# A change to a kernel

A Trainium2 kernel in raw Bass. Each change is traced through the code before it is run; then its result is given, and at the end why.

## The inputs

From the reference program:

~~~python
kernel_name = 'mk_conv_preact_d4_conv_nchw128_r4_c3ca42'
~~~

The reference program's inputs, by name, type and shape:

~~~text
x: float32 [4, 32, 16, 16]
L0_conv_w1: float32 [8, 32]
L0_conv_b1: float32 [8]
L0_conv_bn_gamma: float32 [8]
L0_conv_bn_beta: float32 [8]
L0_conv_bn_mean: float32 [8]
L0_conv_bn_var: float32 [8]
L0_conv_w2: float32 [49, 8]
L0_conv_b2: float32 [49]
L1_conv_conv1_w: float32 [32, 32, 3, 3]
L1_conv_conv1_b: float32 [32]
L1_conv_bn1_g: float32 [32]
L1_conv_bn1_b: float32 [32]
L1_conv_bn1_m: float32 [32]
L1_conv_bn1_v: float32 [32]
L1_conv_off_w: float32 [18, 32, 3, 3]
L1_conv_off_b: float32 [18]
L1_conv_dconv_w: float32 [32, 32, 3, 3]
L1_conv_dconv_b: float32 [32]
L1_conv_bn2_g: float32 [32]
L1_conv_bn2_b: float32 [32]
L1_conv_bn2_m: float32 [32]
L1_conv_bn2_v: float32 [32]
L2_conv_w_d: float32 [5, 32, 32, 1, 9]
L2_conv_w_u: float32 [5, 32, 32, 1, 9]
L2_conv_w_r: float32 [5, 32, 32, 9, 1]
L2_conv_w_l: float32 [5, 32, 32, 9, 1]
L3_conv_gn_weight: float32 [32]
L3_conv_gn_bias: float32 [32]
L3_conv_w1: float32 [64, 32]
L3_conv_b1: float32 [64]
L3_conv_w2: float32 [32, 64]
L3_conv_b2: float32 [32]
~~~

## The kernel

This version passes the check below. Parts that the changes do not touch are left out, as marked.

~~~python
from contextlib import ExitStack
import concourse.bass as bass
from concourse import mybir
F32 = mybir.dt.float32
BF16 = mybir.dt.bfloat16
ALU = mybir.AluOpType
ACT = mybir.ActivationFunctionType
AX = mybir.AxisListType
B, C, H, W = 4, 32, 16, 16
P = B * C
HW = H * W
Q = 32
RANK = 8
K7 = 7
FILTERS = RANK + 1
HALO7 = 8 + K7 - 1
ROWS7 = 11
UNITS7 = 5
HID_BANKS = (1, 2, 0, 1)
TAPS = 9
PAD = H + 2
OFFS = 2 * TAPS * B
NB = 3
STEPS = 20
LANE = 4 * H
DOTS = 4
ROUND = 12582912.0
KNN = 9
LINE = 96
LINES = 3
G = LINES * B
PARTS3 = 3 * KNN * B
SPAN = LINE * LINES
VAR, GAMMA, BIAS, MEAN, BETA = (NB * i for i in range(5))
W1R = 5 * NB
GN_W, GN_B, FFN_B2, FFN_B1, EPS, OFF_B = (W1R + RANK * B + i for i in range(6))
NPAR = OFF_B + OFFS
C_AVG, C_PAIR, C_NORM, C_DOTS = 0, P, 2 * P, 2 * P + B
C_BASE = C_DOTS + DOTS * DOTS * B
C_IOTA = C_BASE + 2 * OFFS
NCST = C_IOTA + 16
CB_EYE, CB_NEG, CB_COUNT, CB_TAP, CB_ONE = 0, LINE, 2 * LINE, 2 * LINE + KNN * B, 2 * LINE + KNN * (B + G)
NCB = CB_ONE + LINE
W_OFF, W_DEF = 0, TAPS * OFFS
NW1 = W_DEF + TAPS * P
WARM = (9, 23, 12, 14, 9, 4)
IMAGE_SHARE = {"vector": (0, 7), "scalar": (7, 11), "gpsimd": (11, 12)}
HAT_GROUPS = ((0, 1), (1, 3), (3, 6), (6, 9))
POOL_UNITS = {(0, 1), (1, 1), (5, 1), (7, 1)}
ABS_AT = (1, 3)
VECTOR_DRAINS = {19, 27, 33, 35}
BAND_LOAD = 10
DOUBLE_AFTER = (21, 25, 29)
BORDERS = 6
SPREAD3 = ((3, 0), (7, 8), (4, 2), (5, 4), (6, 6))
DOTS_FIRST = 2
HALVES = (slice(0, P), slice(P, HW))
H_BANKS, Y_BANKS = ((0, 2), (4, 5)), (3, 6)
def pieces(step):
    r = H // 2 ** (5 - step % 5)
    if step // 5 % 2:
        r = (H - r) % H
    return [(r, 0, H - r)] + ([(0, H - r, r)] if r else [])
def updates(steps):
    return sum(len(pieces(n)) for n in range(steps))
def build(nc, x_d, par_d, ident_d, taps_d, wconv_d, wa_d, wb_d, wc_d, cst_d, sel_d, sel0_d, cb_d, out_d):
    with ExitStack() as ctx:
        def sb(name, shape, dt=F32):
            return ctx.enter_context(nc.sbuf_tensor(name, shape, dt))
        def sem(name):
            return ctx.enter_context(nc.semaphore(name))
        def view(ap, *dims):
            return bass.AP(ap.tensor, ap.offset, [list(ap.ap[0])] + [list(d) for d in dims])
        ps = ctx.enter_context(nc.psum_tensor("ps", [P, 8, 512], F32))
        par = sb("par", [P, NPAR])
        ident = sb("ident", [P, P])
        cst = sb("cst", [P, NCST])
        sel = sb("sel", [PARTS3, KNN * P], BF16)
        cb = sb("cb", [P, NCB], BF16)
        taps7 = sb("taps7", [P, FILTERS, HALO7, W])
        sel0 = sb("sel0", [3 * Q, RANK * P], BF16)
        zeros = sb("zeros", [P, 512], BF16)
        wa = sb("wa", [P, NW1])
        wconv = sb("wconv", [3 * C, 3 * C])
        wband = sb("wband", [P, STEPS, 12, C])
        wc = sb("wc", [P, 4 * P])
        bnstd = sb("bnstd", [P, NB])
        bnscale = sb("bnscale", [P, NB])
        bnrec = sb("bnrec", [P, NB])
        bnshift = sb("bnshift", [P, NB])
        bnt = sb("bnt", [P, NB])
        x0 = sb("x0", [P, HW])
        x1 = sb("x1", [P, HW])
        x2 = sb("x2", [P, HW])
        x3 = sb("x3", [P, HW])
        st6 = sb("st6", [P, 5, 6])
        mv = sb("mv", [P, 5, 2])
        std = sb("std", [P, 5])
        rstd = sb("rstd", [P, 5])
        g0 = sb("g0", [P, HW])
        g0t = sb("g0t", [P, 2, P])
        f0 = sb("f0", [Q, HW])
# ... lines 103 to 105 left out
        prod3 = sb("prod3", [P, 2 * UNITS7, HW])
        prod0 = prod3[:, :, :].rearrange("p (u r) n -> p u r n", r=2)
        part0 = sb("part0", [P, 8, HW])
        g1x = sb("g1x", [3 * C, B, PAD * W])
        g1 = sb("g1", [P, HW])
        a1x = sb("a1x", [P, 3, PAD * W])
        base = sb("base", [P, 2, OFFS])
        base0 = sb("base0", [P, 2, 2 * B, 16])
        pos = sb("pos", [P, 2, OFFS])
        hats = sb("hats", [P, 2, TAPS, 2 * B, 16])
        mixed = sb("mixed", [P, 2, TAPS * P])
        st = sb("st", [P, 2, 2, B, HW])
        s = sb("s", [P, 2, 2, B, HW])
        r1 = sb("r1", [P, HW])
        g2 = sb("g2", [P, HW])
        yt = sb("yt", [P, B, LANE])
        ytb = sb("ytb", [P, B, LANE])
        t3 = sb("t3", [P, HW])
        g3p = sb("g3p", [P, PAD * PAD])
        avp = sb("avp", [P, PAD, PAD])
        maps = sb("maps", [P, 1 + DOTS, PAD * PAD])
        norms0 = sb("norms0", [B, SPAN + 2 * PAD + 2])
        dots0 = sb("dots0", [DOTS * B, SPAN + 2 * PAD + 2])
        lap = sb("lap", [P, 3, HW])
        df = sb("df", [P, 2, HW])
        mm = sb("mm", [P, 4])
        kn = sb("kn", [P, SPAN], BF16)
        nn = sb("nn", [LINE, KNN, G])
        nc_ = sb("nc_", [LINE, KNN, G])
        pr = sb("pr", [LINE, KNN, G])
        rec = sb("rec", [LINE, KNN, G])
        sim = sb("sim", [LINE, KNN, G])
        ex = sb("ex", [LINE, KNN, G])
        above = sb("above", [LINE, KNN - 1, KNN, G], BF16)
        wts = sb("wts", [LINE, KNN, G])
        den = sb("den", [LINE, G])
        rden = sb("rden", [LINE, G])
        wf = sb("wf", [LINE, KNN, G])
        wrest = sb("wrest", [LINE, KNN, G])
        wparts = sb("wparts", [LINE, LINES, 3, KNN * B], BF16)
        wrows = sb("wrows", [PARTS3, SPAN], BF16)
        sum3 = sb("sum3", [P, 3, HW])
        gn = sb("gn", [P, 12])
        gnout = sb("gnout", [P, HW])
        enh = sb("enh", [P, HW])
        hff = sb("hff", [P, 2, HW])
        xe = sb("xe", [P, HW])
        y = sb("y", [P, HW])
        x_loaded, par_loaded, ident_loaded = sem("x_loaded"), sem("par_loaded"), sem("ident_loaded")
        taps_loaded, late_taps_loaded, sel0_loaded = sem("taps_loaded"), sem("late_taps_loaded"), sem("sel0_loaded")
        wa_loaded, band_loaded = sem("wa_loaded"), (sem("band_loaded"), sem("late_band_loaded"))
        cst_loaded, wc_loaded, stored = sem("cst_loaded"), sem("wc_loaded"), sem("stored")
        v_step, a_step, g_step = sem("v_step"), sem("a_step"), sem("g_step")
        bn_std, zeros_ready = sem("bn_std"), sem("zeros_ready")
        bn_ready, borders_zeroed = sem("bn_ready"), sem("borders_zeroed")
        var_ready, std_ready = sem("var_ready"), sem("std_ready")
        g0_ready, g0_turned, g0t_ready = sem("g0_ready"), sem("g0_turned"), sem("g0t_ready")
        f_done, f_ready, fparts_ready = sem("f_done"), sem("f_ready"), sem("fparts_ready")
        hid_done, hid_ready, filt_done = sem("hid_done"), sem("hid_ready"), sem("filt_done")
        prod0_ready, fold0_ready, sum0_ready = sem("prod0_ready"), sem("fold0_ready"), sem("sum0_ready")
        g1_ready, g1_laid = sem("g1_ready"), sem("g1_laid")
        conv_done, a1_ready = sem("conv_done"), sem("a1_ready")
        a1_left, a1_right, off_done = sem("a1_left"), sem("a1_right"), sem("off_done")
        base_ready = sem("base_ready")
        mixed_done, mixed_ready = sem("mixed_done"), sem("mixed_ready")
        pos_ready, own_dist_ready, dist_ready = sem("pos_ready"), sem("own_dist_ready"), sem("dist_ready")
        absd_ready, hats_ready = sem("absd_ready"), sem("hats_ready")
        prod_v, prod_g = sem("prod_v"), sem("prod_g")
        turned, drained_a, drained_v = sem("turned"), sem("drained_a"), sem("drained_v")
        sampled, r1_ready = sem("sampled"), sem("r1_ready")
        g2_ready = sem("g2_ready")
        y_laid = (sem("pair0_laid"), sem("pair1_laid"))
        z_done, band_doubled = sem("z_done"), sem("band_doubled")
        pair_updated = (sem("pair0_updated"), sem("pair1_updated"))
        t_laid = sem("t_laid")
        g3_ready, g3p_ready, sq_ready, map_v, map_g = (
            sem("g3_ready"), sem("g3p_ready"), sem("sq_ready"), sem("map_v"), sem("map_g"))
        avg_done, av_ready, lap_ready = sem("avg_done"), sem("av_ready"), sem("lap_ready")
        norms_done, norms0_ready, norms_turned = sem("norms_done"), sem("norms0_ready"), sem("norms_turned")
        dots_done, dots0_ready, dots_turned = sem("dots_done"), sem("dots0_ready"), sem("dots_turned")
        mm_ready, df_ready = sem("mm_ready"), sem("df_ready")
        nc_ready, pr_ready, rec_ready = sem("nc_ready"), sem("pr_ready"), sem("rec_ready")
        kn_ready, above_ready, rank_done = sem("kn_ready"), sem("above_ready"), sem("rank_done")
        nn_ready, sim_ready, ex_ready = sem("nn_ready"), sem("sim_ready"), sem("ex_ready")
        gn_in, gn_paired, gn_std = sem("gn_in"), sem("gn_paired"), sem("gn_std")
        gn_ready, gnout_ready = sem("gn_ready"), sem("gnout_ready")
        wparts_ready, wparts_turned = sem("wparts_ready"), sem("wparts_turned")
        wrows_ready, wb_done, p3_ready = sem("wrows_ready"), sem("wb_done"), sem("p3_ready")
        s3_ready, acc3_done = sem("s3_ready"), sem("acc3_done")
        enh_ready, h_done, h_a, h_v = sem("enh_ready"), sem("h_done"), sem("h_a"), sem("h_v")
        ffn_done, xe_ready, y_ready = sem("ffn_done"), sem("xe_ready"), sem("y_ready")
        def group_of(k):
            return next(c for c, (k0, k1) in enumerate(HAT_GROUPS) if k0 <= k < k1)
        def hat_group(c):
            k0, k1 = HAT_GROUPS[c]
            return view(hats[:, 0, k0, 0, 0:1], (TAPS * 8 * 16, 2), (16, 8 * (k1 - k0)), (1, 16))
        def distances(c):
            k0, k1 = HAT_GROUPS[c]
            return (view(pos[:, 0, 8 * k0:8 * k0 + 1], (OFFS, 2), (1, 8 * (k1 - k0)), (0, 16)),
                    view(cst[:, C_IOTA:C_IOTA + 1], (0, 2), (0, 8 * (k1 - k0)), (1, 16)))
        def flat_group(c):
            k0, k1 = HAT_GROUPS[c]
            return view(hats[:, 0, k0, 0, 0:1], (TAPS * 8 * 16, 2), (1, 128 * (k1 - k0)))
        def inner(padded):
            return padded[:, 1:1 + H, 1:1 + W]
        def rows(flat):
            return flat.rearrange("p (h w) -> p h w", w=W)
        g3v = g3p[:, :].rearrange("p (h w) -> p h w", w=PAD)
        def to_columns(b, j):
            return (view(g2[Q * b:Q * b + Q, j:j + 1], (4, 4), (W, H)),
                    view(yt[Q * j:Q * j + Q, b, 0:1], (H, 4), (1, H)))
        def to_rows(pair, j, i):
            return (view(yt[Q * j:Q * j + Q, 2 * pair, i:i + 1], (LANE, 2), (H, 4), (4, 4)),
                    view(ytb[Q * i:Q * i + Q, 2 * pair, j:j + 1], (LANE, 2), (4, 4), (W, 4)))
        def to_image(b, i):
            return (view(ytb[Q * i:Q * i + Q, b, 0:1], (W, 4), (1, W)),
                    view(t3[Q * b:Q * b + Q, W * i:W * i + 1], (4 * W, 4), (1, W)))
        def to_taps(b, dx):
            frm, to = max(dx - 1, 0), max(1 - dx, 0)
            n = W - abs(dx - 1)
            return (rows(g1[Q * b:Q * b + Q, :])[:, :, frm:frm + n],
                    rows(g1x[C * dx:C * dx + C, b, W:W + HW])[:, :, to:to + n])
        def images(engine):
            share = IMAGE_SHARE[engine]
            return [(n // 3, n % 3) for n in range(*share)]
        def moves(pair, engine):
            share = {"vector": (0, 4), "scalar": (4, 7), "gpsimd": (7, 8)}[engine]
            return [(2 * pair + n // 4, n % 4) for n in range(*share)]
        def turns(pair, engine):
            share = {"vector": (0, 9), "scalar": (9, 14), "gpsimd": (14, 16)}[engine]
            return [(pair, n // 4, n % 4) for n in range(*share)]
        block = ctx.enter_context(nc.Block())
        @block.sync
        def _(sp):
            sp.dma_start(x0[:, :], x_d).then_inc(x_loaded, 16)
            sp.dma_start(par[:, :], par_d).then_inc(par_loaded, 16)
            sp.dma_start(ident[:, :], ident_d).then_inc(ident_loaded, 16)
            sp.dma_start(taps7[:, 0:4, :, :], taps_d[:, 0:4, :, :]).then_inc(taps_loaded, 16)
            sp.dma_start(sel0[:, :], sel0_d).then_inc(sel0_loaded, 16)
            sp.dma_start(taps7[:, 4:FILTERS, :, :], taps_d[:, 4:FILTERS, :, :]).then_inc(late_taps_loaded, 16)
            sp.dma_start(cst[:, :], cst_d).then_inc(cst_loaded, 16)
            sp.dma_start(wconv[:, :], wconv_d).then_inc(wa_loaded, 16)
            sp.dma_start(wa[:, 0:W_DEF], wa_d[:, 0:W_DEF]).then_inc(wa_loaded, 16)
            sp.dma_start(wa[:, W_DEF:NW1], wa_d[:, W_DEF:NW1]).then_inc(wa_loaded, 16)
            for n in range(0, STEPS, BAND_LOAD):
                sp.dma_start(wband[:, n:n + BAND_LOAD, :, :], wb_d[:, n:n + BAND_LOAD, :, :]).then_inc(band_loaded[n // BAND_LOAD], 16)
            sp.dma_start(wc[:, :], wc_d).then_inc(wc_loaded, 16)
            sp.dma_start(sel[:, :], sel_d).then_inc(wc_loaded, 16)
            sp.dma_start(cb[:, :], cb_d).then_inc(wc_loaded, 16)
            for n, pixels in enumerate(HALVES):
                sp.wait_ge(y_ready, n + 1)
                sp.dma_start(out_d[:, pixels], y[:, pixels]).then_inc(stored, 16)
            sp.wait_ge(stored, 32)
        @block.gpsimd
        def _(g):
            own = [0]
            def step(ins):
                own[0] += 1
                ins.then_inc(g_step, 1)
                g.wait_ge(g_step, own[0])
            g.memset(a1x[:, :, :], 0.0).then_inc(borders_zeroed, 1)
            g.memset(avp[:, :, :], 0.0).then_inc(borders_zeroed, 1)
            g.memset(kn[:, :], 1.0).then_inc(borders_zeroed, 1)
            g.memset(norms0[:, :], 0.0).then_inc(borders_zeroed, 1)
            g.memset(dots0[:, :], 0.0).then_inc(borders_zeroed, 1)
            g.wait_ge(prod0_ready, 1)
            step(g.tensor_tensor(part0[:, 1, :], part0[:, 0, :], prod0[:, 0, 0, :], ALU.add))
            g.wait_ge(prod0_ready, 2)
            step(g.tensor_tensor(part0[:, 2, :], part0[:, 1, :], prod0[:, 1, 0, :], ALU.add))
            step(g.tensor_tensor(part0[:, 3, :], part0[:, 2, :], prod0[:, 1, 1, :], ALU.add))
            g.wait_ge(fold0_ready, 1)
            g.tensor_tensor(part0[:, 5, :], part0[:, 3, :], part0[:, 4, :], ALU.add).then_inc(sum0_ready, 1)
            g.wait_ge(borders_zeroed, BORDERS)
            g.wait_ge(g1_ready, 1)
            for b, dx in images("gpsimd"):
                src, dst = to_taps(b, dx)
                g.tensor_copy(dst, src).then_inc(g1_laid, 1)
            g.wait_ge(g1_laid, 3 * B)
            g.wait_ge(cst_loaded, 16)
            g.wait_ge(par_loaded, 16)
            step(g.tensor_tensor(base[:, :, :], cst[:, C_BASE:C_BASE + 2 * OFFS].rearrange("p (a b) -> p a b", a=2),
                                 view(par[:, OFF_B:OFF_B + 1], (0, 2), (1, OFFS)), ALU.add))
            g.tensor_tensor(base0[:, :, :, :], view(base[:, 0, 0:1], (OFFS, 2), (1, 2 * B), (0, 16)),
                            view(cst[:, C_IOTA:C_IOTA + 1], (0, 2), (0, 2 * B), (1, 16)),
                            ALU.subtract).then_inc(base_ready, 1)
            g.wait_ge(pos_ready, 1)
            def distance(c):
                dist, grid = distances(c)
                g.tensor_tensor(hat_group(c), dist, grid, ALU.subtract).then_inc(dist_ready, 1)
            def multiply(k, half):
                g.wait_ge(hats_ready, group_of(k) + 1)
                if k >= 2:
                    g.wait_ge(turned, 4 * (k - 1))
                g.tensor_tensor(
                    st[:, k % 2, half, :, :].rearrange("p b (y x) -> p b y x", x=W),
                    view(hats[:, half, k, 0, 0:1], (16, B), (1, H), (0, W)),
                    view(hats[:, half, k, B, 0:1], (16, B), (0, H), (1, W)), ALU.mult).then_inc(prod_g, 1)
            distance(1)
            units = sorted(POOL_UNITS)
            multiply(*units[0])
            multiply(*units[1])
            distance(3)
            for k, half in units[2:]:
                multiply(k, half)
            g.wait_ge(g2_ready, 1)
            for pair in range(2):
                for b, j in moves(pair, "gpsimd"):
                    src, dst = to_columns(b, j)
                    g.tensor_copy(dst, src).then_inc(y_laid[pair], 1)
            for pair in range(2):
                g.wait_ge(pair_updated[pair], updates(STEPS // 2))
                for turn in turns(pair, "gpsimd"):
                    src, dst = to_rows(*turn)
                    g.tensor_copy(dst, src).then_inc(y_laid[pair], 1)
            for pair in range(2):
                g.wait_ge(pair_updated[pair], updates(STEPS))
                for b, i in moves(pair, "gpsimd"):
                    src, dst = to_image(b, i)
                    g.tensor_copy(dst, src).then_inc(t_laid, 1)
            g.wait_ge(g3_ready, 1)
            g.wait_ge(g3p_ready, 3)
            g.tensor_tensor(maps[:, 4, 0:305], g3p[:, 0:305], g3p[:, 19:324], ALU.mult).then_inc(map_g, 1)
            g.wait_ge(av_ready, 1)
            g.tensor_tensor(rows(lap[:, 1, :]), avp[:, 1:1 + H, 0:W], avp[:, 1:1 + H, 2:2 + W],
                            ALU.add).then_inc(lap_ready, 1)
            g.wait_ge(gn_ready, 1)
            g.tensor_scalar(rows(gnout[:, :]), g3v[:, 1:1 + H, 1:1 + W], gn[:, 3:4], par[:, GN_B:GN_B + 1],
                            ALU.mult, ALU.add).then_inc(gnout_ready, 1)
            g.wait_ge(df_ready, 1)
            step(g.tensor_scalar(df[:, 1, :], df[:, 0, :], 7.0, ROUND, ALU.mult, ALU.add))
            g.tensor_scalar(view(kn[:, 0:1], (PAD, H), (1, W)), rows(df[:, 1, :]), ROUND - 1.0, float(KNN),
                            ALU.subtract, ALU.min).then_inc(kn_ready, 1)
            g.wait_ge(gnout_ready, 1)
            g.wait_ge(p3_ready, 2)
            g.tensor_tensor(sum3[:, 0, :], prod3[:, 8, :], gnout[:, :], ALU.add).then_inc(s3_ready, 1)
            g.wait_ge(enh_ready, 2)
            g.tensor_tensor(xe[:, :], enh[:, :], x3[:, :], ALU.add).then_inc(xe_ready, 1)
        @block.scalar
        def _(a):
            def norm_std(n):
                a.wait_ge(var_ready, n + 1)
                a.activation(std[:, n:n + 1], mv[:, n, 1:2], ACT.Sqrt,
                             bias=par[:, EPS:EPS + 1]).then_inc(std_ready, 1)
            a.wait_ge(zeros_ready, 1)
            a.activation(std[:, 4:5], zeros[:, 0:1], ACT.Sqrt).then_inc(a_step, 1)
            a.wait_ge(par_loaded, 16)
            norm_std(0)
            a.activation(bnstd[:, :], par[:, VAR:VAR + NB], ACT.Sqrt,
                         bias=par[:, EPS:EPS + 1]).then_inc(bn_std, 1)
            a.wait_ge(bn_ready, 1)
            a.wait_ge(f_done, 1)
            a.activation(f0[:, :], ps[0:Q, 0, 0:HW], ACT.Relu, bias=bnshift[0:Q, 0:1],
                         scale=bnscale[0:Q, 0:1]).then_inc(f_ready, 1)
            a.activation(fparts[0:Q, :], ps[0:Q, 0, 0:HW], ACT.Relu, bias=bnshift[0:Q, 0:1],
                         scale=bnscale[0:Q, 0:1]).then_inc(f_ready, 1)
            for i in range(4):
                a.wait_ge(hid_done, i + 1)
                a.activation(hid[:, 2 * i:2 * i + 2, :].rearrange("p r n -> p (r n)"), ps[:, HID_BANKS[i], :],
                             ACT.Copy).then_inc(hid_ready, 1)
            norm_std(1)
            a.wait_ge(borders_zeroed, BORDERS)
            a.wait_ge(g1_ready, 1)
            for b, dx in images("scalar"):
                src, dst = to_taps(b, dx)
                a.activation(dst, src, ACT.Copy).then_inc(g1_laid, 1)
            a.wait_ge(conv_done, 1)
            a.activation(a1x[:, 1, W:W + HW], ps[:, 0, 0:HW], ACT.Relu, bias=bnshift[:, 1:2],
                         scale=bnscale[:, 1:2]).then_inc(a1_ready, 1)
            a.wait_ge(a1_ready, 1)
            a.activation(rows(a1x[:, 2, W:W + HW])[:, :, 0:W - 1], rows(a1x[:, 1, W:W + HW])[:, :, 1:W],
                         ACT.Copy).then_inc(a1_left, 1)
            def mixed_out(n):
                a.wait_ge(mixed_done, n + 1)
                a.activation(mixed[:, n // 3, 384 * (n % 3):384 * (n % 3) + 384], ps[:, 1 + n, 0:384],
                             ACT.Copy).then_inc(mixed_ready, 1)
            def hat(c):
                a.wait_ge(absd_ready, c + 1)
                a.activation(flat_group(c), flat_group(c), ACT.Relu, bias=1.0).then_inc(hats_ready, 1)
            def double_band(n):
                a.wait_ge(band_loaded[n // BAND_LOAD], 16)
                a.mul(wband[:, n, :, :], wband[:, n, :, :], 2.0).then_inc(band_doubled, 1)
            mixed_out(0)
            hat(0)
            mixed_out(1)
            mixed_out(2)
            hat(1)
            for n in range(3, 6):
                mixed_out(n)
            for e in range(4 * TAPS):
                if e == 4:
                    hat(2)
                if e == 12:
                    hat(3)
                if e in VECTOR_DRAINS:
                    continue
                k, kb, pair = e // 4, e // 2 % 2, e % 2
                a.wait_ge(turned, e + 1)
                if k >= 2:
                    a.wait_ge(sampled, 2 * (k - 2) + kb + 1)
                a.activation(s[:, k % 2, kb, 2 * pair:2 * pair + 2, :], ps[:, 1 + e % 6, :],
                             ACT.Copy).then_inc(drained_a, 1)
                if e in DOUBLE_AFTER:
                    double_band(DOUBLE_AFTER.index(e))
            a.wait_ge(sampled, 2 * TAPS)
            a.activation(r1[:, :], ps[:, 0, 0:HW], ACT.Relu, bias=bnshift[:, 2:3],
                         scale=bnscale[:, 2:3]).then_inc(r1_ready, 1)
            norm_std(2)
            a.wait_ge(g2_ready, 1)
            for pair in range(2):
                for b, j in moves(pair, "scalar"):
                    src, dst = to_columns(b, j)
                    a.activation(dst, src, ACT.Copy).then_inc(y_laid[pair], 1)
            for n in range(len(DOUBLE_AFTER), STEPS):
                double_band(n)
            for pair in range(2):
                a.wait_ge(pair_updated[pair], updates(STEPS // 2))
                for turn in turns(pair, "scalar"):
                    src, dst = to_rows(*turn)
                    a.activation(dst, src, ACT.Copy).then_inc(y_laid[pair], 1)
            for pair in range(2):
                a.wait_ge(pair_updated[pair], updates(STEPS))
                for b, i in moves(pair, "scalar"):
                    src, dst = to_image(b, i)
                    a.activation(dst, src, ACT.Copy).then_inc(t_laid, 1)
            norm_std(3)
            a.wait_ge(g3_ready, 1)
            a.wait_ge(g3p_ready, 3)
            a.activation(maps[:, 0, :], g3p[:, :], ACT.Square).then_inc(sq_ready, 1)
            a.wait_ge(avg_done, 1)
            a.activation(inner(avp), rows(ps[:, 0, 0:HW]), ACT.Copy).then_inc(av_ready, 1)
            a.wait_ge(norms_done, 1)
            a.activation(norms0[:, 0:PAD * PAD], ps[0:B, 7, 0:PAD * PAD], ACT.Copy).then_inc(norms0_ready, 1)
            a.wait_ge(gn_paired, 1)
            a.activation(gn[:, 1:2], ps[:, 5, 0:1], ACT.Sqrt, bias=par[:, EPS:EPS + 1]).then_inc(gn_std, 1)
# ... lines 440 to 442 left out
            a.wait_ge(dots_done, 1)
            a.activation(dots0[:, 0:PAD * PAD], ps[0:DOTS * B, 1, 0:PAD * PAD], ACT.Copy).then_inc(dots0_ready, 1)
            a.wait_ge(sim_ready, 3)
            a.activation(ex[:, :, :], sim[:, :, :], ACT.Exp).then_inc(ex_ready, 1)
            a.wait_ge(wparts_turned, 1)
            a.activation(wrows[:, :], ps[0:PARTS3, 0, 0:SPAN], ACT.Copy).then_inc(wrows_ready, 1)
            for n, pixels in enumerate(HALVES):
                a.wait_ge(h_done, 2 * n + 1)
# ... lines 451 to 453 left out
        def _(v):
            own = [0]
            def step(ins):
                own[0] += 1
                ins.then_inc(v_step, 1)
                v.wait_ge(v_step, own[0])
            def stats(n, image):
                step(v.bn_stats(st6[:, n, :], image))
                v.bn_aggr(mv[:, n, :], st6[:, n, :]).then_inc(var_ready, 1)
            def rstd_of(n):
                v.wait_ge(std_ready, n + 1)
                step(v.reciprocal(rstd[:, n:n + 1], std[:, n:n + 1]))
            def normed(n, out, image, signal):
                v.wait_ge(var_ready, n + 1)
                rstd_of(n)
                v.tensor_scalar(out, image, mv[:, n, 0:1], rstd[:, n:n + 1], ALU.subtract,
                                ALU.mult).then_inc(signal, 1)
            v.memset(zeros[:, :], 0.0).then_inc(zeros_ready, 1)
            v.memset(g1x[:, :, :], 0.0).then_inc(borders_zeroed, 1)
            v.wait_ge(x_loaded, 16)
# ... lines 474 to 520 left out
            v.wait_ge(off_done, 1)
            v.wait_ge(base_ready, 1)
            v.tensor_tensor(hat_group(0), view(ps[:, 7, 0:1], (OFFS, 2), (1, 2 * B), (0, 16)),
                            base0[:, :, :, :], ALU.add).then_inc(own_dist_ready, 1)
            v.tensor_tensor(pos[:, :, :], ps[:, 7, 0:2 * OFFS].rearrange("p (a b) -> p a b", a=2),
                            base[:, :, :], ALU.add).then_inc(pos_ready, 1)
            def minus_abs(c):
                if c in (0, 2):
                    v.wait_ge(own_dist_ready, c // 2 + 1)
                else:
                    v.wait_ge(dist_ready, c // 2 + 1)
                v.scalar_tensor_tensor(out=flat_group(c), in0=flat_group(c), scalar=-1.0, in1=flat_group(c),
                                       op0=ALU.mult, op1=ALU.min).then_inc(absd_ready, 1)
            def drain(e):
                k, kb, pair = e // 4, e // 2 % 2, e % 2
                v.wait_ge(turned, e + 1)
                if k >= 2:
                    v.wait_ge(sampled, 2 * (k - 2) + kb + 1)
                v.tensor_copy(s[:, k % 2, kb, 2 * pair:2 * pair + 2, :],
                              ps[:, 1 + e % 6, :].rearrange("p (a b) -> p a b", a=2)).then_inc(drained_v, 1)
            minus_abs(0)
            minus_abs(1)
            for k in range(TAPS):
                for half in range(2):
                    if (k, half) in POOL_UNITS:
# ... lines 546 to 562 left out
            for e in sorted(VECTOR_DRAINS):
                if e // 4 == TAPS - 1:
                    drain(e)
            v.wait_ge(r1_ready, 1)
# ... lines 567 to 570 left out
            for pair in range(2):
                for b, j in moves(pair, "vector"):
                    src, dst = to_columns(b, j)
                    v.tensor_copy(dst, src).then_inc(y_laid[pair], 1)
            for n in range(STEPS):
                tens = yt if n < STEPS // 2 else ytb
                for pair in range(2):
                    v.wait_ge(z_done, 2 * n + pair + 1)
                    for frm, to, count in pieces(n):
                        lanes = view(tens[:, 2 * pair, to:to + 1], (H, 8), (1, count))
                        v.scalar_tensor_tensor(out=lanes, in0=view(ps[:, pair, frm:frm + 1], (H, 8), (1, count)),
                                               scalar=0.0, in1=lanes, op0=ALU.max,
                                               op1=ALU.add).then_inc(pair_updated[pair], 1)
                    if n == STEPS // 2 - 1:
                        v.wait_ge(pair_updated[pair], updates(STEPS // 2))
                        for turn in turns(pair, "vector"):
                            src, dst = to_rows(*turn)
                            v.tensor_copy(dst, src).then_inc(y_laid[pair], 1)
                    if n == STEPS - 1:
                        v.wait_ge(pair_updated[pair], updates(STEPS))
                        for b, i in moves(pair, "vector"):
                            src, dst = to_image(b, i)
# ... lines 593 to 658 left out
            every = view(rden[:, 0:1], (0, KNN), (B, LINES), (1, B))
            def part(n):
                return view(wparts[:, 0, n, 0:1], (B, KNN), (PARTS3, LINES), (1, B))
            v.tensor_tensor(wf[:, :, :].rearrange(four, b=B), wts[:, :, :].rearrange(four, b=B), every,
                            ALU.mult).then_inc(v_step, 1)
            own[0] += 1
            step(v.tensor_tensor(part(0), wts[:, :, :].rearrange(four, b=B), every, ALU.mult))
            step(v.tensor_tensor(wrest[:, :, :].rearrange(four, b=B), wf[:, :, :].rearrange(four, b=B), part(0),
                                 ALU.subtract))
            step(v.tensor_copy(part(1), wrest[:, :, :].rearrange(four, b=B)))
            v.tensor_tensor(part(2), wrest[:, :, :].rearrange(four, b=B), part(1),
                            ALU.subtract).then_inc(wparts_ready, 1)
            at = [k // 3 * PAD + k % 3 for k in range(KNN)]
# ... lines 672 to 698 left out
        def _(t):
            def keep_warm(count, bank):
                for _ in range(count):
                    t.matmul(ps[:, bank, :], zeros[:, 0:P], zeros[:, :], start=True, stop=True)
            t.wait_ge(zeros_ready, 1)
            keep_warm(WARM[0], 7)
            t.wait_ge(ident_loaded, 16)
# ... lines 706 to 712 left out
            def filters(i):
                n = 2 if i < UNITS7 - 1 else 1
                out = ps[:, 3 + i, 0:n * HW].rearrange("p (r y x) -> p r y x", r=n, x=W)
                for half in range(2):
                    lo = 3 if half == 0 else 0
                    y0 = 0 if half == 0 else H - ROWS7
                    last = t.matmul(out[:, :, y0:y0 + ROWS7, :], g0t[:, half, :],
                                    taps7[:, 2 * i:2 * i + n, lo:lo + ROWS7, :],
                                    start=(half == 0), stop=(half == 1), skip_group_check=True)
                last.then_inc(filt_done, 1)
            def spread(i):
                if i == 3:
                    t.wait_ge(hid_ready, 1)
                for j in range(2):
                    r = 2 * i + j
                    last = t.matmul(ps[:, HID_BANKS[i], HW * j:HW * j + HW], sel0[:, P * r:P * r + P], fparts[:, :],
                                    start=True, stop=True)
                last.then_inc(hid_done, 1)
# ... lines 731 to 744 left out
            keep_warm(WARM[1], 1)
            t.wait_ge(wa_loaded, 48)
            t.wait_ge(g1_laid, 3 * B)
            for dy in range(3):
                for b in range(B):
                    last = t.matmul(ps[Q * b:Q * b + Q, 0, 0:HW], wconv[:, C * dy:C * dy + C],
                                    g1x[:, b, W * dy:W * dy + HW], start=(dy == 0), stop=(dy == 2))
            last.then_inc(conv_done, 1)
            t.wait_ge(a1_ready, 1)
            for dx in (1, 0, 2):
# ... lines 755 to 758 left out
                for dy in range(3):
                    col = W_OFF + OFFS * (3 * dy + dx)
                    for half in range(2):
                        at = (8 * half + dy) * W
                        for low in (0, 64):
                            last = t.matmul(ps[low:low + 64, 7, OFFS * half:OFFS * half + OFFS],
                                            a1x[:, dx, at + low:at + low + 64], wa[:, col:col + OFFS],
                                            start=(dx == 1 and dy == half == 0),
                                            stop=(dx == 2 and dy == 2), skip_group_check=True)
            last.then_inc(off_done, 1)
            def mix(n):
                half, c = n // 3, n % 3
                at = W + P * half
                t.matmul(ps[:, 1 + n, 0:384], a1x[:, 1, at:at + P],
                         wa[:, W_DEF + 384 * c:W_DEF + 384 * c + 384], start=True, stop=True).then_inc(mixed_done, 1)
            for n in range(6):
                mix(n)
            def drained(e):
                v_count = sum(d <= e for d in VECTOR_DRAINS)
                if e in VECTOR_DRAINS:
                    t.wait_ge(drained_v, v_count)
                else:
                    t.wait_ge(drained_a, e + 1 - v_count)
            def products_of(k, half):
                done = [(i, h) for i in range(k + 1) for h in range(2) if (i, h) <= (k, half)]
                pool = sum(u in POOL_UNITS for u in done)
                if (k, half) in POOL_UNITS:
                    t.wait_ge(prod_g, pool)
                else:
                    t.wait_ge(prod_v, len(done) - pool)
            def turn_hats(k, kb, pair, halves):
                e = 4 * k + 2 * kb + pair
                for i in range(2):
                    for half in halves:
                        last = t.transpose(ps[:, 1 + e % 6, HW * i + P * half:HW * i + P * half + P],
                                           st[:, k % 2, half, 2 * pair + i, P * kb:P * kb + P], ident[:, :])
                if 1 in halves:
                    last.then_inc(turned, 1)
            def sample(k):
                for kb in range(2):
                    for pair in range(2):
                        drained(4 * k + 2 * kb + pair)
                    for b in range(B):
                        col = TAPS * C * b + C * k
                        last = t.matmul(ps[Q * b:Q * b + Q, 0, 0:HW], mixed[:, kb, col:col + C],
                                        s[:, k % 2, kb, b, :], start=(k == 0 and kb == 0),
                                        stop=(k == TAPS - 1 and kb == 1))
                    last.then_inc(sampled, 1)
            t.wait_ge(mixed_ready, 4)
            for half in range(2):
                products_of(0, half)
                for kb in range(2):
                    for pair in range(2):
                        turn_hats(0, kb, pair, (half,))
            for k in range(1, TAPS):
                products_of(k, 0)
                products_of(k, 1)
# ... lines 816 to 823 left out
                sample(k - 1)
            sample(TAPS - 1)
            t.wait_ge(r1_ready, 1)
            keep_warm(WARM[2], 7)
            for n in range(STEPS):
                tens = yt if n < STEPS // 2 else ytb
                t.wait_ge(band_doubled, n + 1)
                for pair in range(2):
                    if n % (STEPS // 2) == 0:
                        t.wait_ge(y_laid[pair], 8 if n == 0 else 8 + 16)
                    else:
                        t.wait_ge(pair_updated[pair], updates(n))
                    for d in (0, -1, 1):
                        frm, to, count = max(d, 0), max(-d, 0), 4 - abs(d)
                        for low in (0, 64):
                            at = 4 * (1 - d) + low // Q
                            last = t.matmul(
                                ps[low:low + 64, pair, 0:2 * LANE].rearrange(
                                    "p (b n) -> p b n", b=2)[:, :, H * to:H * (to + count)],
                                wband[:, n, at:at + 2, :].rearrange("p a c -> p (a c)"),
                                tens[:, 2 * pair:2 * pair + 2, H * frm:H * (frm + count)],
                                start=(d == 0), stop=(d == 1), skip_group_check=True)
# ... lines 846 to 853 left out
            def dots(m):
                t.wait_ge(*((map_v, m + 1) if m < 3 else (map_g, 1)))
                off = (1, PAD - 1, PAD, PAD + 1)[m]
                return t.matmul(ps[0:DOTS * B, 1, 0:324 - off],
                                cst[:, C_DOTS + DOTS * B * m:C_DOTS + DOTS * B * (m + 1)],
                                maps[:, 1 + m, 0:324 - off], start=(m == 0), stop=(m == DOTS - 1),
                                skip_group_check=True)
# ... lines 861 to 921 left out
                t.wait_ge(enh_ready, n + 1)
                for i in range(2):
                    t.matmul(ps[:, H_BANKS[n][i], 0:P], wc[:, P * i:P * i + P], enh[:, pixels], start=True,
                             stop=True).then_inc(h_done, 1)
            for n, pixels in enumerate(HALVES):
                for i, ready in ((0, h_a), (1, h_v)):
                    t.wait_ge(ready, n + 1)
                    last = t.matmul(ps[:, Y_BANKS[n], 0:P], wc[:, P * (2 + i):P * (3 + i)], hff[:, i, pixels],
                                    start=(i == 0), stop=(i == 1))
                last.then_inc(ffn_done, 1)
def kernel(**inputs):
    import ml_dtypes
    import numpy as np
    import concourse.bacc as bacc
    from concourse.bass_utils import run_bass_kernel_spmd
    f = {k: np.asarray(v) for k, v in inputs.items()}
    f32 = np.float32
    def per_channel(a):
        return np.tile(a, B)[:, None]
    def per_map(a):
        return np.concatenate([np.repeat(a, B), np.ones(P - RANK * B, f32)])[:, None]
    w1 = np.zeros((B, C, RANK, B), f32)
    for b in range(B):
        w1[b, :, :, b] = f['L0_conv_w1'].T
    off_b = np.repeat(f['L1_conv_off_b'], B)
    par = np.concatenate([
        np.concatenate([per_map(f['L0_conv_' + r]), per_channel(f['L1_conv_' + c1]),
                        per_channel(f['L1_conv_' + c2])], 1)
        for r, c1, c2 in (('bn_var', 'bn1_v', 'bn2_v'), ('bn_gamma', 'bn1_g', 'bn2_g'),
                          ('b1', 'conv1_b', 'dconv_b'), ('bn_mean', 'bn1_m', 'bn2_m'),
                          ('bn_beta', 'bn1_b', 'bn2_b'))
    ] + [w1.reshape(P, RANK * B), per_channel(f['L3_conv_gn_weight']),
         per_channel(f['L3_conv_gn_bias']), per_channel(f['L3_conv_b2']),
         np.tile(f['L3_conv_b1'], 2)[:, None],
         np.full((P, 1), 1e-5, f32), np.tile(off_b, (P, 1))], 1)
    filt = np.concatenate([f['L0_conv_b2'][:, None], f['L0_conv_w2']], 1).reshape(K7, K7, FILTERS)
    taps = np.zeros((8, W, FILTERS, HALO7, W), f32)
    for n in range(8):
        for x in range(W):
            for xo in range(max(0, x - 3), min(W, x + 4)):
                taps[n, x, :, n:n + K7, xo] = filt[::-1, x - xo + 3, :].T
    off = np.zeros((B, C, TAPS, TAPS, 2, B), f32)
    deform = np.zeros((B, C, B, TAPS, C), f32)
    for b in range(B):
        off[b, :, :, :, :, b] = f['L1_conv_off_w'].reshape(TAPS, 2, C, TAPS).transpose(2, 3, 0, 1)
        deform[b, :, b, :, :] = f['L1_conv_dconv_w'].reshape(C, C, TAPS).transpose(1, 2, 0)
    wa = np.concatenate([off.reshape(P, -1), deform.reshape(P, -1)], 1)
    wconv = f['L1_conv_conv1_w'].transpose(3, 1, 2, 0).reshape(3 * C, 3 * C)
    wb = np.concatenate([f['L2_conv_' + n].reshape(5, C, C, TAPS) for n in ('w_d', 'w_u', 'w_r', 'w_l')])
    wb = wb[:, :, :, ::-1].transpose(2, 0, 3, 1)
    band = np.zeros((4, C, STEPS, 12, C), f32)
    for a in range(4):
        band[a, :, :, a:a + TAPS, :] = wb
    wc = np.zeros((P, 4, P), f32)
    for b in range(B):
        i, j = b // 2, b % 2
        wc[C * b:C * b + C, i, 64 * j:64 * j + 64] = f['L3_conv_w1'].T
        wc[64 * j:64 * j + 64, 2 + i, C * b:C * b + C] = f['L3_conv_w2'].T
    part = np.arange(P)
    cst = np.zeros((P, NCST), f32)
    cst[:, C_AVG:C_AVG + P] = (part[:, None] // C == part[None, :] // C) / f32(C)
    cst[:, C_PAIR:C_PAIR + P] = (part[:, None] // 2 == part[None, :] // 2) / f32(2)
    cst[part, C_NORM + part // C] = 1
    for m in range(DOTS):
        cst[part, C_DOTS + DOTS * B * m + B * m + part // C] = 1
    base = np.zeros((P, 2, TAPS, 2, B), f32)
    for half in range(2):
        for k in range(TAPS):
            base[:, half, k, 0, :] = (8 * half + part // W - 1 + k // 3)[:, None]
            base[:, half, k, 1, :] = (part % W - 1 + k % 3)[:, None]
    cst[:, C_BASE:C_BASE + 2 * OFFS] = base.reshape(P, -1)
    cst[:, C_IOTA:C_IOTA + 16] = np.arange(16)
    sel = np.zeros((3, KNN, B, KNN, P), f32)
    for k in range(KNN):
        sel[:, k, part // C, k, part] = 1
    cb = np.zeros((P, NCB), f32)
    cb[:LINE, CB_EYE:CB_EYE + LINE] = np.eye(LINE)
    cb[:LINE, CB_NEG:CB_NEG + LINE] = -np.eye(LINE)
    for b in range(B):
        cb[C * b, CB_COUNT + b:CB_COUNT + KNN * B:B] = -1
    cb[0, CB_TAP:CB_TAP + KNN * G] = np.repeat(np.arange(KNN), G)
    cb[0, CB_ONE:CB_ONE + LINE] = 1
    sel0 = np.zeros((3, RANK * B, RANK, P), f32)
    for r in range(RANK):
        sel0[:, B * r + part // C, r, part] = 1
    arrays = {'x': f['x'].reshape(P, HW), 'par': par, 'ident': np.eye(P, dtype=f32),
              'taps': taps.reshape(P, FILTERS, HALO7, W), 'wconv': wconv, 'wa': wa, 'wb': band.reshape(P, STEPS, 12, C),
              'wc': wc.reshape(P, -1), 'cst': cst}
    arrays = {f'in_{k}': np.ascontiguousarray(v, dtype=f32) for k, v in arrays.items()}
    for k, v in (('sel', sel.reshape(PARTS3, -1)), ('sel0', sel0.reshape(3 * Q, -1)), ('cb', cb)):
        arrays['in_' + k] = v.astype(ml_dtypes.bfloat16)
    nc = bacc.Bacc("TRN2", target_bir_lowering=False, num_devices=1)
    args = [nc.dram_tensor(k, a.shape, F32 if a.dtype == f32 else BF16, kind="ExternalInput").ap()
            for k, a in arrays.items()]
    out = nc.dram_tensor("out", (P, HW), F32, kind="ExternalOutput").ap()
    build(nc, *args, out)
    got = run_bass_kernel_spmd(nc, [arrays], core_ids=[0]).results[0]["out"]
    return got.reshape(B, C, H, W)
~~~

## The check

Each version is built for the chip and then run in the instruction-level simulator with its race detector on. The run must end, and the outputs must be finite and agree with the reference within bounds. A version can fail by a data race, a semaphore race, a deadlock, NaN or inf, wrong values, a read of memory that it has not written, or a refusal by the build. The simulator fills memory that was never written with NaN and refuses most reads of bytes that still belong to an earlier tile.

## Change 1, to the kernel above

~~~diff
--- before.py
+++ after.py
@@ -49,7 +49,6 @@
 POOL_UNITS = {(0, 1), (1, 1), (5, 1), (7, 1)}
 ABS_AT = (1, 3)
 VECTOR_DRAINS = {19, 27, 33, 35}
-BAND_LOAD = 10
 DOUBLE_AFTER = (21, 25, 29)
 BORDERS = 6
 SPREAD3 = ((3, 0), (7, 8), (4, 2), (5, 4), (6, 6))
@@ -153,7 +152,7 @@
         y = sb("y", [P, HW])
         x_loaded, par_loaded, ident_loaded = sem("x_loaded"), sem("par_loaded"), sem("ident_loaded")
         taps_loaded, late_taps_loaded, sel0_loaded = sem("taps_loaded"), sem("late_taps_loaded"), sem("sel0_loaded")
-        wa_loaded, band_loaded = sem("wa_loaded"), (sem("band_loaded"), sem("late_band_loaded"))
+        wa_loaded, band_zeroed, band_loaded = sem("wa_loaded"), sem("band_zeroed"), sem("band_loaded")
         cst_loaded, wc_loaded, stored = sem("cst_loaded"), sem("wc_loaded"), sem("stored")
         v_step, a_step, g_step = sem("v_step"), sem("a_step"), sem("g_step")
         bn_std, zeros_ready = sem("bn_std"), sem("zeros_ready")
@@ -247,8 +246,8 @@
             sp.dma_start(wconv[:, :], wconv_d).then_inc(wa_loaded, 16)
             sp.dma_start(wa[:, 0:W_DEF], wa_d[:, 0:W_DEF]).then_inc(wa_loaded, 16)
             sp.dma_start(wa[:, W_DEF:NW1], wa_d[:, W_DEF:NW1]).then_inc(wa_loaded, 16)
-            for n in range(0, STEPS, BAND_LOAD):
-                sp.dma_start(wband[:, n:n + BAND_LOAD, :, :], wb_d[:, n:n + BAND_LOAD, :, :]).then_inc(band_loaded[n // BAND_LOAD], 16)
+            for a in range(4):
+                sp.dma_start(wband[Q * a:Q * a + Q, :, a:a + TAPS, :], wb_d).then_inc(band_loaded, 16)
             sp.dma_start(wc[:, :], wc_d).then_inc(wc_loaded, 16)
             sp.dma_start(sel[:, :], sel_d).then_inc(wc_loaded, 16)
             sp.dma_start(cb[:, :], cb_d).then_inc(wc_loaded, 16)
@@ -288,6 +287,12 @@
             g.tensor_tensor(base0[:, :, :, :], view(base[:, 0, 0:1], (OFFS, 2), (1, 2 * B), (0, 16)),
                             view(cst[:, C_IOTA:C_IOTA + 1], (0, 2), (0, 2 * B), (1, 16)),
                             ALU.subtract).then_inc(base_ready, 1)
+            g.wait_ge(base_ready, 1)
+            for a in (1, 2):
+                part = slice(Q * a, Q * a + Q)
+                g.memset(wband[part, :, 0:a, :], 0.0).then_inc(band_zeroed, 1)
+                g.memset(wband[part, :, a + TAPS:12, :], 0.0).then_inc(band_zeroed, 1)
+            g.wait_ge(band_zeroed, 6)
             g.wait_ge(pos_ready, 1)
             def distance(c):
                 dist, grid = distances(c)
@@ -381,8 +386,14 @@
             def hat(c):
                 a.wait_ge(absd_ready, c + 1)
                 a.activation(flat_group(c), flat_group(c), ACT.Relu, bias=1.0).then_inc(hats_ready, 1)
+            a.wait_ge(zeros_ready, 1)
+            for edge in (wband[0:Q, :, TAPS:12, :], wband[3 * Q:P, :, 0:3, :]):
+                a.activation(edge.rearrange("p n t c -> p n (t c)"), view(zeros[0:Q, 0:1], (0, STEPS), (1, 3 * C)),
+                             ACT.Copy).then_inc(band_zeroed, 1)
             def double_band(n):
-                a.wait_ge(band_loaded[n // BAND_LOAD], 16)
+                if n == 0:
+                    a.wait_ge(band_zeroed, 6)
+                    a.wait_ge(band_loaded, 64)
                 a.mul(wband[:, n, :, :], wband[:, n, :, :], 2.0).then_inc(band_doubled, 1)
             mixed_out(0)
             hat(0)
@@ -969,9 +980,6 @@
     wconv = f['L1_conv_conv1_w'].transpose(3, 1, 2, 0).reshape(3 * C, 3 * C)
     wb = np.concatenate([f['L2_conv_' + n].reshape(5, C, C, TAPS) for n in ('w_d', 'w_u', 'w_r', 'w_l')])
     wb = wb[:, :, :, ::-1].transpose(2, 0, 3, 1)
-    band = np.zeros((4, C, STEPS, 12, C), f32)
-    for a in range(4):
-        band[a, :, :, a:a + TAPS, :] = wb
     wc = np.zeros((P, 4, P), f32)
     for b in range(B):
         i, j = b // 2, b % 2
@@ -1005,7 +1013,7 @@
     for r in range(RANK):
         sel0[:, B * r + part // C, r, part] = 1
     arrays = {'x': f['x'].reshape(P, HW), 'par': par, 'ident': np.eye(P, dtype=f32),
-              'taps': taps.reshape(P, FILTERS, HALO7, W), 'wconv': wconv, 'wa': wa, 'wb': band.reshape(P, STEPS, 12, C),
+              'taps': taps.reshape(P, FILTERS, HALO7, W), 'wconv': wconv, 'wa': wa, 'wb': wb,
               'wc': wc.reshape(P, -1), 'cst': cst}
     arrays = {f'in_{k}': np.ascontiguousarray(v, dtype=f32) for k, v in arrays.items()}
     for k, v in (('sel', sel.reshape(PARTS3, -1)), ('sel0', sel0.reshape(3 * Q, -1)), ('cb', cb)):
~~~

### Trace

1. Hunks in order.
- `BAND_LOAD` is deleted.
- The pair of `band_loaded` semaphores becomes `band_zeroed` and one `band_loaded`. The number of semaphores stays at two.
- Sync: two full-width loads of `wband` become four, each into 32 partitions and 9 of the 12 tap columns.
- Pool: after `base_ready`, four memsets of `wband` and `g.wait_ge(band_zeroed, 6)`.
- Scalar: two Copy activations from `zeros` into `wband`. `double_band` waits only at `n == 0`, on 6 and 64.
- Host: the array `band` is dropped, and `'wb'` is passed unpadded.

2. Shapes of the load. The concatenation gives (20, 32, 32, 9). After `[:, :, :, ::-1].transpose(2, 0, 3, 1)` it is (32, 20, 9, 32), and `np.ascontiguousarray` lays it out. The destination `wband[Q * a:Q * a + Q, :, a:a + TAPS, :]` is (32, 20, 9, 32) for a=0 (partitions 0-31, columns 0:9), a=1 (32-63, 1:10) and a=3 (96-127, 3:12). The largest end is 12, within the tensor. The old host code did `band[a, :, :, a:a + TAPS, :] = wb`, which places the same values in the same rows. Partitions come from dim 0 only, and each run is 288 floats, 1152 bytes. A DMA has 32*20 = 640 such runs, so the descriptor limit is far off. Values and bounds agree.

3. Is every complement byte zeroed? Complements are a=0: 9:12; a=1: 0:1 and 10:12; a=2: 0:2 and 11:12; a=3: 0:3. Pool's `for a in (1, 2)` writes `0:a` and `a + TAPS:12`, which is 0:1, 10:12, then 0:2, 11:12. Scalar's `wband[0:Q, :, TAPS:12, :]` is a=0 9:12, and `wband[3 * Q:P, :, 0:3, :]` is a=3 0:3. All six pieces are present, each over all 20 steps. Nothing stays NaN in `wband`.

4. Can the writers collide? DMA, Pool and Scalar all write `wband` with no order between them. For each partition group the column ranges are complementary, and Pool's groups 1 and 2 differ from Scalar's 0 and 3. No byte has two of these writers. Could a coarse race check flag interleaved strided ranges? The passing code already has Pool's `distance(1)` writing `hat_group(1)` unordered with Vector's work on `hat_group(0)`, and those interleave across the two halves; that only shows an interleaving the check tolerates, while the disjointness itself is by the indices above.

5. Operand legality. Pool memsets fp32 in SBUF from partitions 32 and 64; the free pattern is (20, a, 32), with the last two dims contiguous. Scalar's output, `edge.rearrange("p n t c -> p n (t c)")`, merges three adjacent taps: step 32 with 32 elements makes one run of 96. Its shape is (32, 20, 96). The input `view(zeros[0:Q, 0:1], (0, STEPS), (1, 3 * C))` is (32, 20, 96), reading the first 96 of 512 bf16 columns with a zero step, and a source may repeat. The input sits on partitions 0-31 and the second output on 96-127; a ScalarE operand takes its start from its own address, and `to_taps` copies on this engine already move between quadrants. bf16 into fp32 is an ordinary Copy cast. `zeros` was filled by Vector's first memset, and `a.wait_ge(zeros_ready, 1)` precedes the read. No printed line writes it again.

6. Counts on `band_zeroed`. Pool adds 2+2 = 4, Scalar 1+1 = 2, so the total is 6. Both waits ask for 6, the whole total, so no alternative set of increments can meet them. `band_loaded`: 4 DMAs of 16 make 64, and the wait asks for 64. The Trainium skill's page on DMA warns that a threshold below the total can be filled by engines of several DMAs in flight; here only the full total satisfies it, so every chunk has landed.

7. Is `double_band` ordered after all its bytes? The first call is at e=21: `DOUBLE_AFTER.index(21)` is 0, and 21 is not in `{19, 27, 33, 35}`, so `continue` does not skip it. There Scalar waits on 6 and 64. Next is e=25 with n=1 and e=29 with n=2, neither skipped; later `range(3, 20)` reaches n=19. All follow n=0 in Scalar's stream, so the waits passed at n=0 cover the entire tensor, its own two edge writes included, since their completion increments are counted in the 6. The old second wait, at n=10, guarded only the late half, now covered by 64. The `a.mul` calls touch separate n slices. PE reads slice n after `t.wait_ge(band_doubled, n + 1)`, and these increments come from one in-order engine. Ordered throughout.

8. Does the Pool wait for 6 close a cycle? Pool needs Scalar's two edges, which stand right after the `a1_left` copy and before `mixed_out(0)`. To reach them Scalar needs `conv_done`, which needs `t.wait_ge(g1_laid, 3 * B)` and `wa_loaded` 48. Pool's single image copy is issued before its new wait, and Vector's and Scalar's earlier copies need `g1_ready`. `g1_ready` takes `sum0_ready`-side work that Pool also issued earlier. The producers of `g1_ready` lie in omitted Vector lines, but nothing printed ties them to Pool work after `base_ready`. Pool itself has signalled `base_ready` before waiting, so Vector can proceed to `pos_ready`. In the other direction, Scalar's wait at e=21 needs Pool's four memsets, which depend only on `base_ready`. No cycle.

9. Neighbours of the Pool memsets. `g.wait_ge(base_ready, 1)` waits for its own previous instruction, a harmless extra wait. The memsets touch no bytes of `base`, `hats` or `st`. Delaying `distance(1)` alters only time. In `sp` the loop name `a` is local, and in Pool `a` and `part` are local too. In the scalar block the loop variable is `edge`, so the engine name `a` survives.

10. Stale names. `BAND_LOAD` and the indexed `band_loaded[...]` appear in no remaining printed line. Lines near the PE loop are left out, but they are marked as untouched, and nothing shown suggests a use there.

11. Weighing. The riskiest new access is `a.mul(wband[:, n, :, :], ...)`, which now depends on four DMAs and two zeroing engines; `a.wait_ge(band_zeroed, 6)` with `a.wait_ge(band_loaded, 64)` at n=0 closes it. Coverage, shapes, counts and the wait graph all agree, so a pass is expected, with the small remainder on the unseen lines.

Verdict before the run: it passes the check (chance of passing: 94 in 100).

### Result

The version passed the check. It also gave the right result on a Trainium2 chip.

## Why change 1 passed

A near version failed with a data race:

~~~text
RaceCondition: Serialization hazard (Pool instruction with Q7 core 2 writing SBUF partitions 32-47 then Pool instruction with Q7 core 0 writing SBUF partitions 32-47): the earlier instruction is Pool instruction #17 and engine Pool is only synchronized with Pool instructions through #16 when the current instruction issues; two Q7 cores both reading, or both writing, the same 16 SBUF partitions at the same time can corrupt data and hang the Pool engine (seen on trn2 hardware). Make the Pool engine wait for the earlier instruction's completion before it issues the current one.
Earlier instruction:
[cut]
~~~

From that version to this one:

~~~diff
--- before.py
+++ after.py
@@ -288,8 +288,10 @@
                             view(cst[:, C_IOTA:C_IOTA + 1], (0, 2), (0, 2 * B), (1, 16)),
                             ALU.subtract).then_inc(base_ready, 1)
+            g.wait_ge(base_ready, 1)
             for a in (1, 2):
                 part = slice(Q * a, Q * a + Q)
                 g.memset(wband[part, :, 0:a, :], 0.0).then_inc(band_zeroed, 1)
                 g.memset(wband[part, :, a + TAPS:12, :], 0.0).then_inc(band_zeroed, 1)
+            g.wait_ge(band_zeroed, 6)
             g.wait_ge(pos_ready, 1)
             def distance(c):
~~~

The easiest place to break is Pool's four `wband` memsets. By the message's rule, two Q7 cores writing the same 16 partitions at the same time can corrupt data and hang Pool. Cores are counted from the operand's start partition. The `base0` instruction covers all 128 partitions from 0, so core 2 writes 32-47. `g.memset(wband[part, :, 0:a, :], 0.0)` for a=1 starts at 32, so core 0 writes 32-47.

The skill page on GPSIMD says a Pool instruction does not hold back the next one, so program order does not separate the two. `g.wait_ge(base_ready, 1)` does: it waits for the completion of `base0`. The near version lacks it, and its message names exactly core 2, then core 0, on 32-47. `step` has already waited for `base`, and a memset that starts at 32 or 64 has no core 2 on 32-47, so the earlier instruction is `base0` and the later one is an a=1 memset.

Among the memsets, the a=1 pair covers 32-63 and the a=2 pair 64-95, and both instructions of a pair share a start, so no core changes hands. Afterwards `distance(1)` starts at 0 again. `g.wait_ge(band_zeroed, 6)` needs all four Pool memsets to finish first; `pos_ready` would not show that. No run of a version lacking only this second wait is shown.

The trace in hindsight. The outcome was right, but the deciding hazard was never examined. Step 9 called `g.wait_ge(base_ready, 1)` "a harmless extra wait"; it is the line that keeps core 2's and core 0's writes to 32-47 apart. Step 8 treated the wait on 6 only as a possible cycle, not as the guard before `distance(1)`. Step 5 gave every Pool memset the free pattern (20, a, 32); the two on `a + TAPS:12` have (20, 3 - a, 32), which does not affect the verdict.

The coverage in step 3, the totals 6 and 64 in step 6 and the e=21, 25, 29 order in step 7 recount correctly. Step 8's remark on what `g1_ready` takes rests on left-out Vector lines; the passing run settles that no deadlock arose there.

To carry over. When Pool compute instructions with different start partitions are placed next to each other, map each Q7 core to its partitions from each operand's start, and look for a wait on the earlier instruction's completion wherever two cores meet on the same 16 partitions.
